# A change to a kernel

A Trainium2 kernel in Tile for eight cores. Each change is traced through the code before it is run; then its result is given, and at the end why.

## The inputs

From the reference program:

~~~python
kernel_name = 'mk_seq_postln_d1_jaxref_r8_14185c'
_drawn_inputs = setup_float32
def setup_float32(seed: int=0):
    np.random.seed(seed)
    _w = jnp.asarray
    def _L0_attn_setup():
        import jax, jax.numpy as jnp
        import numpy as np
        HIDDEN = 256
        NUM_HEADS = 16
        HEAD_SIZE = HIDDEN // NUM_HEADS
        SEQ = 256
        BATCH = 2
        def alibi_causal_bias(seq_len: int, num_heads: int) -> jnp.ndarray:
            i = jnp.arange(seq_len)[:, None]
            j = jnp.arange(seq_len)[None, :]
            dist = -(i - j).astype(jnp.float32)
            causal = jnp.where(j > i, -jnp.inf, 0.0)
            base = jnp.where(j > i, 0.0, dist) + causal
            if num_heads <= 8:
                slopes = jnp.asarray([1.0 / 2 ** k for k in range(num_heads)], jnp.float32)
            else:
                slopes = jnp.asarray([1.0 / 2 ** (k / 2) for k in range(num_heads)], jnp.float32)
            return slopes[None, :, None, None] * dist[None, None] * (j <= i)[None, None] + causal[None, None]
        key = jax.random.key(0)
        ks = jax.random.split(key, 3)
        sd = 1.0 / np.sqrt(HIDDEN)
        return {'x': jax.random.normal(ks[0], (BATCH, SEQ, HIDDEN), jnp.float32), 'Wqkv': jax.random.normal(ks[1], (HIDDEN, 3 * HIDDEN), jnp.float32) * sd, 'bqkv': jnp.zeros((3 * HIDDEN,), jnp.float32), 'Wo': jax.random.normal(ks[2], (HIDDEN, HIDDEN), jnp.float32) * sd, 'bo': jnp.zeros((HIDDEN,), jnp.float32)}
    _L0_attn_in = _L0_attn_setup()
    def _L0_ffn_setup():
        import jax, jax.numpy as jnp
        import numpy as np
        D_MODEL = 256
        D_EXPERT = 1024
        EPS = 1e-08
        def ternary_quant(w):
            scale = jnp.mean(jnp.abs(w)) + EPS
            q = jnp.clip(jnp.round(w / scale), -1.0, 1.0) * scale
            return w + jax.lax.stop_gradient(q - w)
        key = jax.random.key(0)
        k_x, k_up, k_gate, k_down = jax.random.split(key, 4)
        std_in = 1.0 / np.sqrt(D_MODEL)
        std_exp = 1.0 / np.sqrt(D_EXPERT)
        return {'x': jax.random.normal(k_x, (4, 256, D_MODEL), dtype=jnp.float32), 'W_up': jax.random.normal(k_up, (D_EXPERT, D_MODEL), dtype=jnp.float32) * std_in, 'W_gate': jax.random.normal(k_gate, (D_EXPERT, D_MODEL), dtype=jnp.float32) * std_in, 'W_down': jax.random.normal(k_down, (D_MODEL, D_EXPERT), dtype=jnp.float32) * std_exp}
    _L0_ffn_in = _L0_ffn_setup()
    _d = {'L0_attn_x': _L0_attn_in['x'], 'L0_attn_Wqkv': _L0_attn_in['Wqkv'], 'L0_attn_bqkv': _L0_attn_in['bqkv'], 'L0_attn_Wo': _L0_attn_in['Wo'], 'L0_attn_bo': _L0_attn_in['bo'], 'L0_ffn_W_up': _L0_ffn_in['W_up'], 'L0_ffn_W_gate': _L0_ffn_in['W_gate'], 'L0_ffn_W_down': _L0_ffn_in['W_down']}
    _x0 = _d['L0_attn_x']
    _d['L0_attn_x'] = jax.random.normal(jax.random.fold_in(jax.random.key(0), 1), (8, 512, 256), dtype=_x0.dtype)
    del _x0
    return _d
def setup_float32(seed=0):
    import zlib
    import numpy as np
    out = dict(_drawn_inputs(seed))
    spreads = {'L0_attn_bqkv': (0.0, 0.1), 'L0_attn_bo': (0.0, 0.1)}
    factors = {}
    for name, (base, spread) in spreads.items():
        noise = np.random.default_rng([zlib.crc32(name.encode()), seed]).standard_normal(out[name].shape)
        drawn = base * np.exp(spread * noise) if base else spread * noise
        out[name] = jnp.asarray(drawn.astype(out[name].dtype))
    for name, factor in factors.items():
        out[name] = (out[name] * factor).astype(out[name].dtype)
    return out
def setup_inputs():
    return {k: jnp.asarray(v).astype(jnp.bfloat16) for k, v in setup_float32(0).items()}
~~~

## The kernel

This version passes the check below.

~~~python
import ml_dtypes
import numpy as np
import concourse.bass as bass
from concourse import mybir
BF = mybir.dt.bfloat16
F32 = mybir.dt.float32
I32 = mybir.dt.int32
ACT = mybir.ActivationFunctionType
ALU = mybir.AluOpType
AX = mybir.AxisListType
ALL8 = ("core_a", "core_b", "hbm")
GROUP = [list(range(8))]
NH, HD, NT, D = 16, 16, 4, 256
AUG, GUARD, KROWS = 96, 64, 109
GROUPS = ((0, 4), (4, 10), (10, 16))
GAMMA = 4
def input_shard_spec():
    return {
        "L0_attn_x": (ALL8, None, None),
        "L0_ffn_W_up": (ALL8, None),
        "L0_ffn_W_gate": (ALL8, None),
        "L0_ffn_W_down": (None, ALL8),
    }
def _bf16_parts(v, n):
    parts, rest = [], np.float64(np.float32(v))
    for _ in range(n):
        p = np.float64(np.float32(rest).astype(ml_dtypes.bfloat16))
        parts.append(p)
        rest = rest - p
    return parts
def _aug_tables():
    pos = np.arange(512)
    sub = pos % 128 // 16
    qa = np.zeros((13, NH, 4, 128), np.float32)
    ka = np.zeros((13, 3, 512), np.float32)
    qg = np.zeros((28, 4, 4, 128), np.float32)
    kg = np.zeros((28, 512), np.float32)
    ka[0:3] = pos - 256
    ka[3:9] = 1.0
    for h in range(NH):
        slope4 = 4.0 * np.float32(1.0 / 2 ** (h / 2))
        for k, p in enumerate(_bf16_parts(slope4, 3)):
            qa[k, h] = p
        rest = -np.float64(slope4) * (pos - 256)
        for k in range(3):
            p = rest.astype(np.float32).astype(ml_dtypes.bfloat16).astype(np.float64)
            qa[3 + k, h] = p.reshape(4, 128)
            rest = rest - p
    for c in range(4):
        ka[9 + c] = (pos // 128 == c) & (sub >= 4)
        qa[9 + c, 4:6, c, 0:64] = -1e30
        for a in range(1, 8):
            kg[7 * c + a - 1] = (pos // 128 == c) & (sub >= a)
            qg[7 * c + a - 1, :, c, 0:16 * a] = -1e30
    bf = lambda v: v.reshape(v.shape[0], -1).astype(ml_dtypes.bfloat16)
    qa = qa.reshape(13, 4, 4, 4, 128).transpose(0, 1, 3, 2, 4)
    return bf(qa), bf(ka), bf(qg.transpose(0, 2, 1, 3)), bf(kg)
class Op:
    def __init__(self, eng, cost, prio, fn, deps=(), alloc=None, frees=()):
        self.eng, self.cost, self.prio, self.fn = eng, cost, prio, fn
        self.deps, self.alloc, self.frees = [d for d in deps if d], alloc, frees
        self.bank = self.start = self.end = None
def plan(ops, banks, hop=0.2, near=0.12, slack=0.05):
    free_at = {}
    pools = {c: {b: 0.0 for b in bs} for c, bs in banks.items()}
    left, order = list(ops), []
    while left:
        best = {}
        for op in left:
            if any(d.end is None for d in op.deps):
                continue
            eng0 = free_at.get(op.eng, 0.0)
            est = max([eng0] + [d.end + (near if d.eng == op.eng else hop) * (d.eng != "pe" or op.eng != "pe") for d in op.deps])
            if op.alloc:
                if not pools[op.alloc]:
                    continue
                est = max(est, min(pools[op.alloc].values()))
            best.setdefault(op.eng, []).append((est, op.prio, op))
        picks = []
        for cands in best.values():
            first = min(c[0] for c in cands)
            picks.append(min((c for c in cands if c[0] <= first + slack), key=lambda c: c[1]))
        est, _, op = min(picks, key=lambda c: (c[0], c[1]))
        if op.alloc:
            pool = pools[op.alloc]
            op.bank = min(pool, key=lambda k: pool[k])
            del pool[op.bank]
        op.start, op.end = est, est + op.cost
        free_at[op.eng] = op.end
        for a in op.frees:
            pools[a.alloc][a.bank] = op.end + hop
        left.remove(op)
        order.append(op)
    return order
def kernel(tc, ins, outs):
    nc = tc.nc
    x, wqkv, bqkv = ins["L0_attn_x"], ins["L0_attn_Wqkv"], ins["L0_attn_bqkv"]
    wo, bo = ins["L0_attn_Wo"], ins["L0_attn_bo"]
    wup, wgate, wdown = ins["L0_ffn_W_up"], ins["L0_ffn_W_gate"], ins["L0_ffn_W_down"]
    out = outs[0]
    qa_d, ka_d, qg_d, kg_d = [nc.inline_tensor(v, name=n) for v, n in zip(_aug_tables(), ("augq", "augk", "guardq", "guardk"))]
    rm_np = np.zeros((128, 6), np.float32)
    for r in range(6):
        rm_np[r * 16:r * 16 + 16, r] = 1.0
    rm_d = nc.inline_tensor(rm_np, name="rowmask")
    from contextlib import ExitStack
    with ExitStack() as ctx:
        const = ctx.enter_context(tc.tile_pool(name="const", bufs=1))
        work = ctx.enter_context(tc.tile_pool(name="work", bufs=2))
        ps = ctx.enter_context(tc.tile_pool(name="ps", bufs=1, space=bass.MemoryType.PSUM))
        flip = [0]
        def nexty():
            flip[0] ^= 1
            return "b5" if flip[0] else "b6"
        x_sb = const.tile([128, NT, D], BF, name="x_sb")
        tab = const.tile([128, 256], BF, name="tab")
        idn, tri = tab[:, 0:128], tab[:, 128:256]
        w_sb = const.tile([128, 2, 768], BF, name="w_sb")
        wu_n = const.tile([128, 256], BF, name="wu_n")
        wg_n = const.tile([128, 256], BF, name="wg_n")
        wd_n = const.tile([128, 2, 128], BF, name="wd_n")
        e0 = const.tile([128, 128], BF, name="e0")
        bvo = const.tile([128, 1024], BF, name="bvo")
        bcol = const.tile([128, 6], F32, name="bcol")
        rm = const.tile([128, 6], F32, name="rm")
        qk = const.tile([128, 3, 2, 512], BF, name="qk")
        qbd = const.tile([128, 4, NT, 4, 128], BF, name="qbd")
        am = const.tile([128, 3, 2], F32, name="am")
        babs = const.tile([128, 6], F32, name="babs")
        wo_sb = const.tile([128, 2, 256], BF, name="wo_sb")
        warm = const.tile([128, 512], BF, name="warm")
        ones_col = const.tile([128, 1], F32, name="ones_col")
        ones_row = const.tile([1, 128], F32, name="ones_row")
        mhalf = const.tile([128, 1], F32, name="mhalf")
        v_sb = const.tile([128, NT, NH, 17], BF, name="v_sb")
        xT = const.tile([128, 2, 512], BF, name="xT")
        E = mybir.EngineType
        pre = ctx.enter_context(ExitStack())
        pre.enter_context(tc.manual_schedule(engines={E.PE, E.DVE, E.Activation, E.Pool, E.SP}))
        wq = wqkv[:, :].rearrange("(k p) c -> p k c", p=128)
        nc.sync.dma_start(out=x_sb[:], in_=x[0].rearrange("(t p) d -> p t d", p=128))
        nc.scalar.dma_start(out=w_sb[:, :, 0:512], in_=wq[:, :, 0:512])
        nc.gpsimd.memset(idn, 1.0)
        nc.gpsimd.affine_select(idn, idn, [[-1, 128]], ALU.is_equal, 0.0, base=0, channel_multiplier=1)
        nc.vector.memset(ones_col[:], 1.0)
        nc.scalar.activation(mhalf[:], ones_col[:], ACT.Copy, scale=-0.5)
        nc.vector.memset(warm[:], 0.0)
        nc.vector.memset(bvo[:, 0:768], 0.0)
        nc.vector.memset(e0[:], 0.0)
        nc.vector.memset(e0[0:1, :], 1.0)
        nc.vector.memset(am[:], 0.0)
        nc.vector.memset(ones_row[:], 1.0)
        nc.vector.memset(qk[64:96, 0, 1, :], 0.0)
        nc.vector.memset(bvo[:, 768:1024], 0.0)
        nc.gpsimd.memset(v_sb[:, :, :, 16:17], 1.0)
        nc.gpsimd.memset(qbd[64:96, 0], 0.0)
        nc.gpsimd.memset(tri, 0.0)
        nc.gpsimd.affine_select(tri, tri, [[1, 128]], ALU.is_ge, -1e30, base=0, channel_multiplier=-1)
        bob = const.tile([128, 256], BF, name="bob")
        xb = const.tile([128, NT, D], F32, name="xb")
        nc.sync.dma_start(out=bvo[0:1, 0:768], in_=bqkv[:].rearrange("(o d) -> o d", o=1))
        nc.sync.dma_start(out=wu_n[:], in_=wup[:, :])
        nc.sync.dma_start(out=wg_n[:], in_=wgate[:, :])
        nc.sync.dma_start(out=wd_n[:], in_=wdown[:, :].rearrange("(k p) e -> p k e", p=128))
        nc.sync.dma_start(out=w_sb[:, :, 512:768], in_=wq[:, :, 512:768])
        nc.sync.dma_start(out=rm[:], in_=rm_d[:, :])
        nc.sync.dma_start(out=qk[AUG:KROWS, :, 1, :], in_=ka_d[:, :].rearrange("p (g i) -> p g i", g=3))
        nc.sync.dma_start(out=qbd[AUG:KROWS].rearrange("p t a r i -> p (t a r i)"), in_=qa_d[:, :])
        nc.sync.dma_start(out=qk[GUARD:GUARD + 28, 0, 1, :], in_=kg_d[:, :])
        nc.sync.dma_start(out=qbd[GUARD:GUARD + 28, 0].rearrange("p a r i -> p (a r i)"), in_=qg_d[:, :])
        nc.sync.dma_start(out=bob[:], in_=bo[:].partition_broadcast(128))
        nc.sync.dma_start(out=wo_sb[:], in_=wo[:, :].rearrange("(k p) c -> p k c", p=128))
        nc.sync.dma_start(out=bvo[0:1, 768:1024], in_=bo[:].rearrange("(o d) -> o d", o=1))
        wps = ps.tile([128, 512], F32, name="wps", tag="b7")
        for _ in range(5):
            nc.tensor.matmul(wps[:], lhsT=warm[:, 0:128], rhs=warm[:], start=True, stop=True)
        for half in range(2):
            tp = ps.tile([128, 2, 256], BF, name="tp", tag=nexty())
            for kt in range(2):
                for t in range(2):
                    nc.tensor.transpose(tp[:, kt, t * 128:(t + 1) * 128], x_sb[:, 2 * half + t, kt * 128:(kt + 1) * 128], idn)
            if half:
                nc.vector.tensor_copy(xT[:, :, 256:512], tp[:])
            else:
                nc.scalar.copy(xT[:, :, 0:256], tp[:])
        nc.tensor.matmul(wps[:], lhsT=warm[:, 0:128], rhs=warm[:], start=True, stop=True)
        bps = ps.tile([128, 6], F32, name="bps", tag="b4")
        for g, (h0, _) in enumerate(GROUPS):
            for which in range(2):
                n, c = 2 * g + which, which * 256
                nc.tensor.matmul(bps[0:96, n:n + 1], lhsT=bvo[:, c + 16 * h0:c + 16 * h0 + 96], rhs=e0[:, 0:1], start=True, stop=True)
        nc.vector.tensor_copy(bcol[0:96, :], bps[0:96, :])
        nc.vector.scalar_tensor_tensor(babs[0:96, :], bcol[0:96, :], -1.0, bcol[0:96, :], ALU.mult, ALU.max)
        part = const.tile([128, 3], F32, name="part")
        junk = const.tile([128, 256], BF, name="junk")
        every = const.tile([1, 8, 3], F32, name="every")
        psum_s = const.tile([1, 3], F32, name="psum_s")
        tot = const.tile([128, 3], F32, name="tot")
        scl = const.tile([128, 3], F32, name="scl")
        thr = const.tile([128, 6], F32, name="thr")
        cy = const.tile([128, 2], F32, name="cy")
        mine = const.tile([128, 768], BF, name="mine")
        tern = const.tile([128, 2, 3, 256], BF, name="tern")
        wall = const.tile([128, 8, 768], BF, name="wall")
        group = lambda h: [g for g, (h0, h1) in enumerate(GROUPS) if h0 <= h < h1][0]
        rows = lambda g: 16 * (GROUPS[g][1] - GROUPS[g][0])
        wn = (wu_n[:], wg_n[:], wd_n[:].rearrange("p k e -> p (k e)"))
        def gather(cc, n, dst, src):
            return cc.remote_dma_broadcast_einops(dst, src, remote_sem=cc.sems[n], repeat="R p f -> S p R f")
        def weight_sums():
            for m in range(3):
                nc.scalar.activation(junk[:], wn[m], ACT.Abs, accum_out=part[:, m:m + 1])
        def weight_totals():
            p3 = ps.tile([1, 3], F32, name="p3", tag="b4")
            nc.tensor.matmul(p3[:], lhsT=ones_col[:], rhs=part[:], start=True, stop=True)
            nc.vector.tensor_copy(psum_s[:], p3[:])
            with tc.collective(replica_groups=GROUP, shared_outs=[every[:]], sems=1) as cc:
                inc = gather(cc, 0, every[:], psum_s[:])
                cc.wait_inc(cc.sems[0], inc, acquire=[every[:]])
        def weight_thresholds():
            n = 1.0 / (1024 * 256)
            nc.vector.tensor_scalar(thr[:, 3:6], tot[:], -0.5 * n, -0.5e-8, ALU.mult, ALU.add)
            nc.vector.tensor_scalar(thr[:, 0:3], tot[:], 0.5 * n, 0.5e-8, ALU.mult, ALU.add)
            nc.vector.tensor_scalar(scl[:], tot[:], n, 1e-8, ALU.mult, ALU.add)
        def weight_quant(m):
            nc.vector.tensor_scalar(tern[:, 0, m, :], wn[m], thr[:, m:m + 1], None, ALU.is_gt)
            nc.vector.tensor_scalar(tern[:, 1, m, :], wn[m], thr[:, 3 + m:4 + m], -1.0, ALU.is_lt, ALU.mult)
        def weight_turn(o, m):
            o.tile = ps.tile([128, 256], F32, name="wt", tag="b%d" % o.bank)
            for k in range(2):
                for sgn in range(2):
                    nc.tensor.matmul(o.tile[:, k * 128:(k + 1) * 128], lhsT=tern[:, sgn, m, k * 128:(k + 1) * 128], rhs=idn, start=sgn == 0, stop=sgn == 1)
        pqs = {}
        def project(g):
            n = rows(g)
            for which in range(2):
                pq = pqs[g, which] = ps.tile([128, 512], F32, name="pq", tag=("b0", "b1", "b2", "b3", "b5", "b6")[2 * g + which])
                for kt in range(2):
                    a = which * 256 + 16 * GROUPS[g][0]
                    nc.tensor.matmul(pq[0:n, :], lhsT=w_sb[:, kt, a:a + n], rhs=xT[:, kt, :], start=kt == 0, stop=kt == 1)
        def keep(g):
            n = rows(g)
            for which in range(2):
                nc.scalar.activation(qk[0:n, g, which, :], pqs[g, which][0:n, :], ACT.Identity, bias=bcol[0:n, 2 * g + which:2 * g + which + 1])
        def peak(g):
            for which in range(2):
                nc.vector.tensor_reduce(am[0:rows(g), g, which:which + 1], pqs[g, which][0:rows(g), :], AX.X, ALU.max, apply_absolute_value=True)
        def spread(t, eng, heads=range(4)):
            for r in heads:
                g = group(4 * t + r)
                n, a = rows(g), 4 * t + r - GROUPS[g][0]
                eng.tensor_scalar(qbd[0:n, t, :, r, :], qk[0:n, g, 0, :].rearrange("p (a i) -> p a i", a=NT), rm[0:n, a:a + 1], None, ALU.mult)
        def values(half):
            pv = ps.tile([128, 2, 256], F32, name="pv", tag=("b0", "b1")[half])
            for k in range(2):
                t = 2 * half + k
                nc.tensor.matmul(pv[:, k, :], lhsT=e0[:], rhs=bvo[:, 512:768], start=True, stop=False)
                for kt in range(2):
                    nc.tensor.matmul(pv[:, k, :], lhsT=xT[:, kt, t * 128:(t + 1) * 128], rhs=w_sb[:, kt, 512:768], start=False, stop=kt == 1)
            return pv
        def keep_values(half, pv):
            nc.scalar.copy(v_sb[:, 2 * half:2 * half + 2, :, 0:16], pv[:].rearrange("p k (h d) -> p k h d", d=16))
        amb = const.tile([128, 3, 2], F32, name="amb")
        amp = const.tile([128, 3, 1], F32, name="amp")
        prod = const.tile([128, 3, 6], F32, name="prod")
        over = const.tile([1, 18], F32, name="over")
        flag = const.tile([1, 1], I32, name="flag")
        weight_sums()
        project(0)
        peak(0)
        keep(0)
        project(1)
        peak(1)
        keep(1)
        project(2)
        pvs = [values(half) for half in range(2)]
        peak(2)
        keep(2)
        for half in range(2):
            keep_values(half, pvs[half])
        for n in range(3):
            nc.tensor.matmul(wps[:], lhsT=warm[:, 0:128], rhs=warm[:], start=True, stop=True)
        nc.vector.tensor_tensor(amb[0:96], am[0:96], babs[0:96].rearrange("p (g w) -> p g w", w=2), ALU.add)
        nc.vector.tensor_tensor(amp[0:96], amb[0:96, :, 0:1], amb[0:96, :, 1:2], ALU.mult)
        nc.vector.tensor_tensor(prod[0:96], amp[0:96].to_broadcast([96, 3, 6]),
                                rm[0:96].rearrange("p (o r) -> p o r", o=1).to_broadcast([96, 3, 6]), ALU.mult)
        pb = ps.tile([1, 18], F32, name="pb", tag="b4")
        nc.tensor.matmul(pb[:], lhsT=ones_col[0:96], rhs=prod[0:96].rearrange("p t r -> p (t r)"), start=True, stop=True)
        spread(0, nc.vector, (0,))
        nc.vector.tensor_scalar(over[:], pb[:], 4.0 * 72.0, None, ALU.is_gt, ALU.add, accum_out=flag[:])
        spread(0, nc.vector, (1, 2, 3))
        weight_totals()
        pre.close()
        unsafe = nc.values_load(flag[0:1, 0:1], min_val=0, max_val=18)
        with tc.If(unsafe > 0, preferred_fallthrough_block=False):
            for t in range(1, 4):
                spread(t, nc.vector)
            mrow = const.tile([128, 4, KROWS], BF, name="mrow")
            ks = const.tile([128, 4, 2, 512], BF, name="ks")
            nc.vector.memset(mrow[:], 0.0)
            for t in range(4):
                for half in range(2):
                    nc.vector.tensor_copy(ks[0:KROWS, t, half, :], qk[0:KROWS, group(4 * t + 2 * half), 1, :])
            with tc.For_i(0, 4) as tv:
                qt = work.tile([128, 2048], BF, name="qt")
                kt = work.tile([128, 2, 512], BF, name="kt")
                nc.vector.tensor_copy(qt[0:KROWS, :], qbd[0:KROWS, bass.ds(tv, 1)].rearrange("p o a r i -> p (o a r i)"))
                nc.vector.tensor_copy(kt[0:KROWS], ks[0:KROWS, bass.ds(tv, 1)].rearrange("p o a i -> p (o a) i"))
                for it in range(NT):
                    n = (it + 1) * 128
                    mx = work.tile([128, 4], F32, name="mx")
                    for r in range(4):
                        sf = ps.tile([128, 512], F32, name="sf", tag="b%d" % r)
                        a = (it * 4 + r) * 128
                        nc.tensor.matmul(sf[:, 0:n], lhsT=qt[0:KROWS, a:a + 128], rhs=kt[0:KROWS, r // 2, 0:n], start=True, stop=False)
                        nc.tensor.matmul(sf[:, it * 128:n], lhsT=tri, rhs=idn, start=False, stop=True)
                        nc.vector.tensor_reduce(mx[:, r:r + 1], sf[:, 0:n], AX.X, ALU.max)
                    nc.vector.tensor_scalar(mx[:], mx[:], -1.0, None, ALU.mult)
                    for c in range(3):
                        nc.vector.tensor_copy(mrow[:, :, AUG + 6 + c], mx[:])
                        if c < 2:
                            nc.vector.tensor_tensor(mx[:], mx[:], mrow[:, :, AUG + 6 + c], ALU.subtract)
                    mt = ps.tile([128, 512], F32, name="mt", tag=nexty())
                    for r in range(4):
                        nc.tensor.matmul(mt[0:KROWS, r * 128:(r + 1) * 128], lhsT=mrow[:, r, :], rhs=idn, start=True, stop=True)
                    a = it * 512
                    nc.vector.tensor_tensor(qt[0:KROWS, a:a + 512], mt[0:KROWS, :], qt[0:KROWS, a:a + 512], ALU.add)
                nc.vector.tensor_copy(qbd[0:KROWS, bass.ds(tv, 1)].rearrange("p o a r i -> p (o a r i)"), qt[0:KROWS, :])
        recv = [const.tile([128, 8, D], BF, name=f"recv{it}") for it in range(NT)]
        late = ctx.enter_context(ExitStack())
        cc = late.enter_context(tc.collective(replica_groups=GROUP, shared_outs=[wall[:]] + [r[:] for r in recv], sems=6))
        order = [0, 1, 2, 3]
        x1 = const.tile([128, NT, D], BF, name="x1")
        ob = const.tile([128, NT, D], BF, name="ob")
        incs, ops = {}, []
        def op(*args, **kw):
            ops.append(Op(*args, **kw))
            return ops[-1]
        def bank(o, shape, dtype, name):
            o.tile = ps.tile(shape, dtype, name=name, tag="b%d" % o.bank)
            return o.tile
        def keep_warm(o, n):
            wps = bank(o, [128, 512], F32, "wps")
            for _ in range(n):
                nc.tensor.matmul(wps[:], lhsT=warm[:, 0:128], rhs=warm[:], start=True, stop=True)
        def turned(src, name, prio, dep):
            res = work.tile([128, 2, 128], BF, name=name)
            def turn(o=None):
                pt = bank(tr, [128, 2, 128], BF, "tp2")
                for k in range(2):
                    nc.tensor.transpose(pt[:, k, :], src[:, k * 128:(k + 1) * 128], idn)
            tr = op("pe", 0.14, prio, turn, [dep], alloc="P")
            cp = op("dve", 0.2, prio, lambda: nc.vector.tensor_copy(res[:], tr.tile[:]), [tr], frees=[tr])
            return res, cp
        def norm(y_op, y_ready, res, dst, prio, last):
            st = work.tile([128, 6], F32, name="st")
            mv = work.tile([128, 2], F32, name="mv")
            ve = work.tile([128, 1], F32, name="ve")
            rs = work.tile([128, 1], F32, name="rs")
            if last:
                ready, src, fr = y_ready, (lambda: y_op.tile[:]), [y_op]
            else:
                s = work.tile([128, D], F32, name="s_res")
                ready = op("dve", 0.335, prio, lambda: nc.vector.tensor_tensor(s[:], y_op.tile[:], res, ALU.add), [y_ready], frees=[y_op])
                src, fr = (lambda: s[:]), []
            a = op("dve", 0.335, prio + 0.01, lambda: nc.vector.bn_stats(st[:], src()), [ready])
            a = op("dve", 0.08, prio + 0.02, lambda: nc.vector.bn_aggr(mv[:], st[:]), [a])
            a = op("dve", 0.07, prio + 0.03, lambda: nc.vector.tensor_scalar(ve[:], mv[:, 1:2], 1e-5, None, ALU.add), [a])
            a = op("pool", 0.51, prio + 0.04, lambda: nc.gpsimd.tensor_tensor(rs[:], ve[:], mhalf[:], ALU.pow), [a])
            return op("dve", 0.45 if last else 0.32, prio + 0.05,
                      lambda: nc.vector.tensor_scalar(dst, src(), mv[:, 0:1], rs[:], ALU.subtract, ALU.mult), [a], frees=fr)
        def post(it, o_sb, ready, prio):
            last = it == order[-1]
            y = None
            if last:
                def residual():
                    bank(y, [128, D], F32, "y")
                    nc.tensor.matmul(y.tile[:], lhsT=idn, rhs=x_sb[:, it, :], start=True, stop=False)
                    nc.tensor.matmul(y.tile[:], lhsT=e0[:], rhs=bvo[:, 768:1024], start=False, stop=False)
                y = op("pe", 0.27, prio(0) - 0.5, residual, [ready], alloc="P")
            oT, c = turned(o_sb[:].rearrange("p h d -> p (h d)"), "oT", prio(0), ready)
            def project(o=None):
                if not last:
                    bank(y, [128, D], F32, "y")
                for k in range(2):
                    nc.tensor.matmul(y.tile[:], lhsT=oT[:, k, :], rhs=wo_sb[:, k, :], start=k == 0 and not last, stop=k == 1)
            pr = op("pe", 0.27, prio(1), project, [c, y], alloc=None if last else "P")
            y = y or pr
            n1 = norm(y, pr, None if last else xb_t[it], x1[:, it, :], prio(1), last)
            if not last:
                ops[-6].deps.append(xb_op[it])
            else:
                kw = op("pe", 1.6, prio(1) + 0.9, lambda: keep_warm(kw, 6), [pr], alloc="S")
                op("pe", 0.0, prio(1) + 0.91, lambda: None, [kw], frees=[kw])
            xT1, c = turned(x1[:, it, :], "x1T", prio(2), n1)
            hs, ups = [], []
            for half in range(2):
                def up(o, half, which):
                    bank(o, [128, 512], F32, "ug"[which])
                    for e in range(4):
                        for k in range(2):
                            a = (2 * which + k) * 128
                            nc.tensor.matmul(o.tile[:, e * 128:(e + 1) * 128], lhsT=wall[:, half * 4 + e, a:a + 128], rhs=xT1[:, k, :], start=k == 0, stop=k == 1)
                q = prio(3 + (0.01 if last else 1) * half)
                u = op("pe", 0.54, q, None, [c, wall_op], alloc="P")
                g = op("pe", 0.54, q + 0.1, None, [c, wall_op, u], alloc="P")
                u.fn = lambda u=u, half=half: up(u, half, 0)
                g.fn = lambda g=g, half=half: up(g, half, 1)
                ups += [u, g]
                th = work.tile([128, 512], BF, name="th", bufs=4)
                h = work.tile([128, 512], BF, name="h", bufs=4)
                ta = op("act", 0.57, q, lambda th=th, u=u: nc.scalar.activation(th[:], u.tile[:], ACT.Tanh, scale=thr[:, 0:1]), [u])
                if last:
                    gs = work.tile([128, 512], BF, name="gs")
                    hu = work.tile([128, 512], BF, name="hub")
                    ga = op("act", 0.57, q + 0.2, lambda gs=gs, g=g: nc.scalar.activation(gs[:], g.tile[:], ACT.Copy, scale=cy[:, 1:2]), [g], frees=[g])
                    a = op("dve", 0.6, q, lambda hu=hu, th=th, u=u: nc.vector.scalar_tensor_tensor(hu[:], th[:], 1.0, u.tile[:], ALU.add, ALU.mult), [ta], frees=[u])
                    a = op("dve", 0.35, q, lambda h=h, hu=hu, gs=gs: nc.vector.tensor_tensor(h[:], hu[:], gs[:], ALU.mult), [a, ga])
                else:
                    hu = work.tile([128, 512], F32, name="hu", bufs=3)
                    a = op("dve", 0.6, q, lambda hu=hu, th=th, u=u: nc.vector.scalar_tensor_tensor(hu[:], th[:], 1.0, u.tile[:], ALU.add, ALU.mult), [ta], frees=[u])
                    a = op("dve", 0.66, q, lambda h=h, hu=hu, g=g: nc.vector.scalar_tensor_tensor(h[:], hu[:], cy[:, 1:2], g.tile[:], ALU.mult, ALU.mult), [a, g], frees=[g])
                hs.append((h, a))
            def down(half):
                if half == 0:
                    bank(y2, [128, D], F32, "y")
                    if last:
                        nc.tensor.matmul(y2.tile[:], lhsT=idn, rhs=x1[:, it, :], start=True, stop=False)
                for e in range(4):
                    nc.tensor.matmul(y2.tile[:], lhsT=hs[half][0][:, e * 128:(e + 1) * 128], rhs=wall[:, half * 4 + e, 512:768],
                                     start=half == 0 and e == 0 and not last, stop=half == 1 and e == 3)
            y2 = op("pe", 0.54, prio(5), lambda: down(0), [hs[0][1]] + ups, alloc="P")
            d1 = op("pe", 0.54, prio(6), lambda: down(1), [hs[1][1], y2])
            n2 = norm(y2, d1, None if last else x1[:, it, :], ob[:, it, :], prio(6), last)
            def send():
                if last:
                    for n in range(2):
                        incs[it, n] = gather(cc, (it, 5)[n], recv[it][64 * n:64 * n + 64], ob[64 * n:64 * n + 64, it, :])
                else:
                    incs[it] = gather(cc, it, recv[it][:], ob[:, it, :])
            op("pool", 0.1, prio(6) + 0.1, send, [n2])
        steps = [(it, t, jt) for it in order for t in range(4) for jt in range(it + 1)]
        xb_t = {it: xb[:, it, :] for it in order}
        sp = {0: None}
        for t in (1, 2, 3):
            sp[t] = op("dve", 1.06, -20 + t, lambda t=t: spread(t, nc.vector))
        def scales():
            nc.vector.tensor_tensor(cy[:, 0:1], thr[:, 0:1], scl[:, 1:2], ALU.mult)
            nc.vector.tensor_tensor(cy[:, 1:2], cy[:, 0:1], scl[:, 2:3], ALU.mult)
        def totals():
            bank(tt, [128, 24], F32, "p24")
            nc.tensor.matmul(tt.tile[:], lhsT=ones_row[:], rhs=every[:].rearrange("p r f -> p (r f)"), start=True, stop=True)
        summed = op("wire", 1.5, 0, lambda: None)
        tt = op("pe", 0.1, -20, totals, [summed], alloc="P")
        tr = op("dve", 0.1, -19, lambda: nc.vector.tensor_reduce(tot[:], tt.tile[:].rearrange("p (r f) -> p f r", f=3), AX.X, ALU.add), [tt], frees=[tt])
        lim = op("dve", 0.25, -18.9, weight_thresholds, [tr])
        cps = []
        for m in range(3):
            q = op("dve", 0.4, -17.5 + 0.1 * m, lambda m=m: weight_quant(m), [lim])
            tw = op("pe", 0.28, -30 + 0.1 * m, None, [q], alloc="P")
            tw.fn = lambda tw=tw, m=m: weight_turn(tw, m)
            cps.append(op("act", 0.27, -30 + 0.1 * m, lambda tw=tw, m=m: nc.scalar.copy(mine[:, m * 256:(m + 1) * 256], tw.tile[:]), [tw], frees=[tw]))
        op("dve", 0.3, -10, scales, [lim])
        wsend = op("pool", 0.1, -10, lambda: incs.__setitem__("w", gather(cc, 4, wall[:], mine[:])), cps)
        nop = op("wire", 5.8, 0, lambda: None, [wsend])
        wall_op = op("pool", 0.1, 0, lambda: cc.wait_inc(cc.sems[4], incs["w"], acquire=[wall[:]]), [nop])
        xb_op = {}
        for n, it in enumerate(order[:-1]):
            xb_op[it] = op("pool", 0.65, 4 * n + 3,
                           lambda it=it: nc.gpsimd.tensor_tensor(xb[:, it, :], x_sb[:, it, :], bob[:], ALU.add))
        def scores(s, it, t, jt):
            bank(s, [128, 512], F32, "s")
            for r, n in ((0, 2), (2, 2)) if t == 2 else ((0, 4),):
                nc.tensor.matmul(s.tile[:, r * 128:(r + n) * 128], lhsT=qk[0:KROWS, group(4 * t + r), 1, jt * 128:(jt + 1) * 128],
                                 rhs=qbd[0:KROWS, t, it, r:r + n, :].rearrange("p r i -> p (r i)"), start=True, stop=True)
        def context(o, p, it, t, jt):
            if t == 0 and jt == 0:
                bank(o, [128, NH, 17], F32, "o_ps")
            for r in range(4):
                nc.tensor.matmul(o.tile[:, 4 * t + r, :], lhsT=p[:, r * 128:(r + 1) * 128], rhs=v_sb[:, jt, 4 * t + r, :],
                                 start=t == 0 and jt == 0 and r == 0, stop=t == 3 and jt == it and r == 3)
        o = None
        for b, (it, t, jt) in enumerate(steps):
            s = op("pe", 0.3 if t == 2 else 0.27, b - 2.2, None, [sp[t]], alloc="S")
            s.fn = lambda s=s, k=(it, t, jt): scores(s, *k)
            p = work.tile([128, 512], BF, name="p", bufs=10)
            e = op("act", 0.49, b, lambda p=p, s=s: nc.scalar.activation(p[:], s.tile[:], ACT.Exp, scale=0.25), [s], frees=[s])
            if jt == it:
                def select(p=p):
                    pr = p[:].rearrange("p (r i) -> p r i", r=4)
                    nc.gpsimd.affine_select(pr, pr, [[0, 4], [1, 128]], ALU.is_ge, 0.0, base=0, channel_multiplier=-1)
                e = op("pool", 0.58, b, select, [e])
            first = t == 0 and jt == 0
            c = op("pe", 0.11, b, None, [e, None if first else prev], alloc="O" if first else None)
            if first:
                o = c
            c.fn = lambda o=o, p=p, k=(it, t, jt): context(o, p, *k)
            prev = c
            if t == 3 and jt == it:
                rec = work.tile([128, NH, 1], F32, name="rec")
                o_sb = work.tile([128, NH, HD], BF, name="o_sb")
                def normalise(o=o, rec=rec, o_sb=o_sb):
                    nc.vector.reciprocal(rec[:], o.tile[:, :, 16:17])
                    nc.vector.tensor_tensor(o_sb[:], o.tile[:, :, 0:16], rec[:].to_broadcast([128, NH, HD]), ALU.mult)
                nn = op("dve", 0.62, -70, normalise, [c], frees=[o])
                post(it, o_sb, nn, (lambda k: k - 60) if it == order[-1] else (lambda k, b=b: b + GAMMA * (k + 1)))
        seq = plan(ops, {"S": [0, 1, 2], "O": [7], "P": [3, 4, 5, 6]})
        main = ctx.enter_context(ExitStack())
        main.enter_context(tc.manual_schedule(engines={E.PE, E.DVE, E.Activation, E.Pool}))
        if True:
            for o in seq:
                o.fn()
            for it in order[:-1]:
                cc.wait_inc(cc.sems[it], incs[it], acquire=[recv[it][:]])
            it = order[-1]
            for n in range(2):
                cc.wait_inc(cc.sems[(it, 5)[n]], incs[it, n], acquire=[recv[it][64 * n:64 * n + 64]])
        main.close()
        late.close()
        for n, it in enumerate(order[:-1]):
            eng = nc.sync if n % 2 == 0 else nc.scalar
            eng.dma_start(out=out[:, it * 128:(it + 1) * 128, :].rearrange("r p f -> p r f"), in_=recv[it][:])
        it = order[-1]
        for n in range(2):
            a = it * 128 + 64 * n
            (nc.sync, nc.scalar)[n].dma_start(out=out[:, a:a + 64, :].rearrange("r p f -> p r f"), in_=recv[it][64 * n:64 * n + 64])
~~~

## The check

Each version is built for the chip and then run in the instruction-level simulator with its race detector on. The run must end, and the outputs must be finite and agree with the reference within bounds. A version can fail by a data race, a semaphore race, a deadlock, NaN or inf, wrong values, a read of memory that it has not written, or a refusal by the build. The simulator fills memory that was never written with NaN and refuses most reads of bytes that still belong to an earlier tile. Tile gives a tile its slot at its first write; tiles of one tag take their slots in the order in which the code first writes them, while other ready work may be reordered; a deadlock over slots is found when the kernel is built.

## Change 1, to the kernel above

~~~diff
--- before.py
+++ after.py
@@ -11,7 +11,7 @@
 ALL8 = ("core_a", "core_b", "hbm")
 GROUP = [list(range(8))]
 NH, HD, NT, D = 16, 16, 4, 256
-AUG, GUARD, KROWS = 96, 64, 109
+AUG, GUARD = 96, 64
 GROUPS = ((0, 4), (4, 10), (10, 16))
 GAMMA = 4
 def input_shard_spec():
@@ -31,10 +31,10 @@
 def _aug_tables():
     pos = np.arange(512)
     sub = pos % 128 // 16
-    qa = np.zeros((13, NH, 4, 128), np.float32)
-    ka = np.zeros((13, 3, 512), np.float32)
-    qg = np.zeros((28, 4, 4, 128), np.float32)
-    kg = np.zeros((28, 512), np.float32)
+    qa = np.zeros((32, NH, 4, 128), np.float32)
+    ka = np.zeros((32, 3, 512), np.float32)
+    qg = np.zeros((32, 4, 4, 128), np.float32)
+    kg = np.zeros((32, 512), np.float32)
     ka[0:3] = pos - 256
     ka[3:9] = 1.0
     for h in range(NH):
@@ -53,7 +53,7 @@
             kg[7 * c + a - 1] = (pos // 128 == c) & (sub >= a)
             qg[7 * c + a - 1, :, c, 0:16 * a] = -1e30
     bf = lambda v: v.reshape(v.shape[0], -1).astype(ml_dtypes.bfloat16)
-    qa = qa.reshape(13, 4, 4, 4, 128).transpose(0, 1, 3, 2, 4)
+    qa = qa.reshape(32, 4, 4, 4, 128).transpose(0, 1, 3, 2, 4)
     return bf(qa), bf(ka), bf(qg.transpose(0, 2, 1, 3)), bf(kg)
 class Op:
     def __init__(self, eng, cost, prio, fn, deps=(), alloc=None, frees=()):
@@ -150,10 +150,8 @@
         nc.vector.memset(e0[0:1, :], 1.0)
         nc.vector.memset(am[:], 0.0)
         nc.vector.memset(ones_row[:], 1.0)
-        nc.vector.memset(qk[64:96, 0, 1, :], 0.0)
         nc.vector.memset(bvo[:, 768:1024], 0.0)
         nc.gpsimd.memset(v_sb[:, :, :, 16:17], 1.0)
-        nc.gpsimd.memset(qbd[64:96, 0], 0.0)
         nc.gpsimd.memset(tri, 0.0)
         nc.gpsimd.affine_select(tri, tri, [[1, 128]], ALU.is_ge, -1e30, base=0, channel_multiplier=-1)
         bob = const.tile([128, 256], BF, name="bob")
@@ -164,10 +162,10 @@
         nc.sync.dma_start(out=wd_n[:], in_=wdown[:, :].rearrange("(k p) e -> p k e", p=128))
         nc.sync.dma_start(out=w_sb[:, :, 512:768], in_=wq[:, :, 512:768])
         nc.sync.dma_start(out=rm[:], in_=rm_d[:, :])
-        nc.sync.dma_start(out=qk[AUG:KROWS, :, 1, :], in_=ka_d[:, :].rearrange("p (g i) -> p g i", g=3))
-        nc.sync.dma_start(out=qbd[AUG:KROWS].rearrange("p t a r i -> p (t a r i)"), in_=qa_d[:, :])
-        nc.sync.dma_start(out=qk[GUARD:GUARD + 28, 0, 1, :], in_=kg_d[:, :])
-        nc.sync.dma_start(out=qbd[GUARD:GUARD + 28, 0].rearrange("p a r i -> p (a r i)"), in_=qg_d[:, :])
+        nc.sync.dma_start(out=qk[AUG:128, :, 1, :], in_=ka_d[:, :].rearrange("p (g i) -> p g i", g=3))
+        nc.sync.dma_start(out=qbd[AUG:128].rearrange("p t a r i -> p (t a r i)"), in_=qa_d[:, :])
+        nc.sync.dma_start(out=qk[GUARD:GUARD + 32, 0, 1, :], in_=kg_d[:, :])
+        nc.sync.dma_start(out=qbd[GUARD:GUARD + 32, 0].rearrange("p a r i -> p (a r i)"), in_=qg_d[:, :])
         nc.sync.dma_start(out=bob[:], in_=bo[:].partition_broadcast(128))
         nc.sync.dma_start(out=wo_sb[:], in_=wo[:, :].rearrange("(k p) c -> p k c", p=128))
         nc.sync.dma_start(out=bvo[0:1, 768:1024], in_=bo[:].rearrange("(o d) -> o d", o=1))
@@ -217,11 +215,19 @@
             with tc.collective(replica_groups=GROUP, shared_outs=[every[:]], sems=1) as cc:
                 inc = gather(cc, 0, every[:], psum_s[:])
                 cc.wait_inc(cc.sems[0], inc, acquire=[every[:]])
+        def weight_scales():
+            p24 = ps.tile([128, 24], F32, name="p24", tag="b2")
+            nc.tensor.matmul(p24[:], lhsT=ones_row[:], rhs=every[:].rearrange("p r f -> p (r f)"), start=True, stop=True)
+            return p24
+        def weight_total(p24):
+            nc.vector.tensor_reduce(tot[:], p24[:].rearrange("p (r f) -> p f r", f=3), AX.X, ALU.add)
         def weight_thresholds():
             n = 1.0 / (1024 * 256)
-            nc.vector.tensor_scalar(thr[:, 3:6], tot[:], -0.5 * n, -0.5e-8, ALU.mult, ALU.add)
-            nc.vector.tensor_scalar(thr[:, 0:3], tot[:], 0.5 * n, 0.5e-8, ALU.mult, ALU.add)
-            nc.vector.tensor_scalar(scl[:], tot[:], n, 1e-8, ALU.mult, ALU.add)
+            nc.gpsimd.tensor_scalar(thr[:, 3:6], tot[:], -0.5 * n, -0.5e-8, ALU.mult, ALU.add)
+            nc.gpsimd.tensor_scalar(thr[:, 0:3], tot[:], 0.5 * n, 0.5e-8, ALU.mult, ALU.add)
+            nc.gpsimd.tensor_scalar(scl[:], tot[:], n, 1e-8, ALU.mult, ALU.add)
+            nc.gpsimd.tensor_tensor(cy[:, 0:1], thr[:, 0:1], scl[:, 1:2], ALU.mult)
+            nc.gpsimd.tensor_tensor(cy[:, 1:2], cy[:, 0:1], scl[:, 2:3], ALU.mult)
         def weight_quant(m):
             nc.vector.tensor_scalar(tern[:, 0, m, :], wn[m], thr[:, m:m + 1], None, ALU.is_gt)
             nc.vector.tensor_scalar(tern[:, 1, m, :], wn[m], thr[:, 3 + m:4 + m], -1.0, ALU.is_lt, ALU.mult)
@@ -269,6 +275,7 @@
         project(0)
         peak(0)
         keep(0)
+        weight_totals()
         project(1)
         peak(1)
         keep(1)
@@ -278,6 +285,7 @@
         keep(2)
         for half in range(2):
             keep_values(half, pvs[half])
+        p24 = weight_scales()
         for n in range(3):
             nc.tensor.matmul(wps[:], lhsT=warm[:, 0:128], rhs=warm[:], start=True, stop=True)
         nc.vector.tensor_tensor(amb[0:96], am[0:96], babs[0:96].rearrange("p (g w) -> p g w", w=2), ALU.add)
@@ -288,31 +296,32 @@
         nc.tensor.matmul(pb[:], lhsT=ones_col[0:96], rhs=prod[0:96].rearrange("p t r -> p (t r)"), start=True, stop=True)
         spread(0, nc.vector, (0,))
         nc.vector.tensor_scalar(over[:], pb[:], 4.0 * 72.0, None, ALU.is_gt, ALU.add, accum_out=flag[:])
+        weight_total(p24)
+        weight_thresholds()
         spread(0, nc.vector, (1, 2, 3))
-        weight_totals()
         pre.close()
         unsafe = nc.values_load(flag[0:1, 0:1], min_val=0, max_val=18)
         with tc.If(unsafe > 0, preferred_fallthrough_block=False):
             for t in range(1, 4):
                 spread(t, nc.vector)
-            mrow = const.tile([128, 4, KROWS], BF, name="mrow")
+            mrow = const.tile([128, 4, 128], BF, name="mrow")
             ks = const.tile([128, 4, 2, 512], BF, name="ks")
             nc.vector.memset(mrow[:], 0.0)
             for t in range(4):
                 for half in range(2):
-                    nc.vector.tensor_copy(ks[0:KROWS, t, half, :], qk[0:KROWS, group(4 * t + 2 * half), 1, :])
+                    nc.vector.tensor_copy(ks[:, t, half, :], qk[:, group(4 * t + 2 * half), 1, :])
             with tc.For_i(0, 4) as tv:
                 qt = work.tile([128, 2048], BF, name="qt")
                 kt = work.tile([128, 2, 512], BF, name="kt")
-                nc.vector.tensor_copy(qt[0:KROWS, :], qbd[0:KROWS, bass.ds(tv, 1)].rearrange("p o a r i -> p (o a r i)"))
-                nc.vector.tensor_copy(kt[0:KROWS], ks[0:KROWS, bass.ds(tv, 1)].rearrange("p o a i -> p (o a) i"))
+                nc.vector.tensor_copy(qt[:, :], qbd[:, bass.ds(tv, 1)].rearrange("p o a r i -> p (o a r i)"))
+                nc.vector.tensor_copy(kt[:], ks[:, bass.ds(tv, 1)].rearrange("p o a i -> p (o a) i"))
                 for it in range(NT):
                     n = (it + 1) * 128
                     mx = work.tile([128, 4], F32, name="mx")
                     for r in range(4):
                         sf = ps.tile([128, 512], F32, name="sf", tag="b%d" % r)
                         a = (it * 4 + r) * 128
-                        nc.tensor.matmul(sf[:, 0:n], lhsT=qt[0:KROWS, a:a + 128], rhs=kt[0:KROWS, r // 2, 0:n], start=True, stop=False)
+                        nc.tensor.matmul(sf[:, 0:n], lhsT=qt[:, a:a + 128], rhs=kt[:, r // 2, 0:n], start=True, stop=False)
                         nc.tensor.matmul(sf[:, it * 128:n], lhsT=tri, rhs=idn, start=False, stop=True)
                         nc.vector.tensor_reduce(mx[:, r:r + 1], sf[:, 0:n], AX.X, ALU.max)
                     nc.vector.tensor_scalar(mx[:], mx[:], -1.0, None, ALU.mult)
@@ -322,10 +331,10 @@
                             nc.vector.tensor_tensor(mx[:], mx[:], mrow[:, :, AUG + 6 + c], ALU.subtract)
                     mt = ps.tile([128, 512], F32, name="mt", tag=nexty())
                     for r in range(4):
-                        nc.tensor.matmul(mt[0:KROWS, r * 128:(r + 1) * 128], lhsT=mrow[:, r, :], rhs=idn, start=True, stop=True)
+                        nc.tensor.matmul(mt[:, r * 128:(r + 1) * 128], lhsT=mrow[:, r, :], rhs=idn, start=True, stop=True)
                     a = it * 512
-                    nc.vector.tensor_tensor(qt[0:KROWS, a:a + 512], mt[0:KROWS, :], qt[0:KROWS, a:a + 512], ALU.add)
-                nc.vector.tensor_copy(qbd[0:KROWS, bass.ds(tv, 1)].rearrange("p o a r i -> p (o a r i)"), qt[0:KROWS, :])
+                    nc.vector.tensor_tensor(qt[:, a:a + 512], mt[:, :], qt[:, a:a + 512], ALU.add)
+                nc.vector.tensor_copy(qbd[:, bass.ds(tv, 1)].rearrange("p o a r i -> p (o a r i)"), qt[:, :])
         recv = [const.tile([128, 8, D], BF, name=f"recv{it}") for it in range(NT)]
         late = ctx.enter_context(ExitStack())
         cc = late.enter_context(tc.collective(replica_groups=GROUP, shared_outs=[wall[:]] + [r[:] for r in recv], sems=6))
@@ -443,36 +452,25 @@
         xb_t = {it: xb[:, it, :] for it in order}
         sp = {0: None}
         for t in (1, 2, 3):
-            sp[t] = op("dve", 1.06, -20 + t, lambda t=t: spread(t, nc.vector))
-        def scales():
-            nc.vector.tensor_tensor(cy[:, 0:1], thr[:, 0:1], scl[:, 1:2], ALU.mult)
-            nc.vector.tensor_tensor(cy[:, 1:2], cy[:, 0:1], scl[:, 2:3], ALU.mult)
-        def totals():
-            bank(tt, [128, 24], F32, "p24")
-            nc.tensor.matmul(tt.tile[:], lhsT=ones_row[:], rhs=every[:].rearrange("p r f -> p (r f)"), start=True, stop=True)
-        summed = op("wire", 1.5, 0, lambda: None)
-        tt = op("pe", 0.1, -20, totals, [summed], alloc="P")
-        tr = op("dve", 0.1, -19, lambda: nc.vector.tensor_reduce(tot[:], tt.tile[:].rearrange("p (r f) -> p f r", f=3), AX.X, ALU.add), [tt], frees=[tt])
-        lim = op("dve", 0.25, -18.9, weight_thresholds, [tr])
+            sp[t] = op("dve", 1.06, -20 + 2 * t, lambda t=t: spread(t, nc.vector))
         cps = []
         for m in range(3):
-            q = op("dve", 0.4, -17.5 + 0.1 * m, lambda m=m: weight_quant(m), [lim])
+            q = op("dve", 0.4, -17.5 + 0.1 * m, lambda m=m: weight_quant(m))
             tw = op("pe", 0.28, -30 + 0.1 * m, None, [q], alloc="P")
             tw.fn = lambda tw=tw, m=m: weight_turn(tw, m)
             cps.append(op("act", 0.27, -30 + 0.1 * m, lambda tw=tw, m=m: nc.scalar.copy(mine[:, m * 256:(m + 1) * 256], tw.tile[:]), [tw], frees=[tw]))
-        op("dve", 0.3, -10, scales, [lim])
         wsend = op("pool", 0.1, -10, lambda: incs.__setitem__("w", gather(cc, 4, wall[:], mine[:])), cps)
         nop = op("wire", 5.8, 0, lambda: None, [wsend])
         wall_op = op("pool", 0.1, 0, lambda: cc.wait_inc(cc.sems[4], incs["w"], acquire=[wall[:]]), [nop])
         xb_op = {}
         for n, it in enumerate(order[:-1]):
             xb_op[it] = op("pool", 0.65, 4 * n + 3,
-                           lambda it=it: nc.gpsimd.tensor_tensor(xb[:, it, :], x_sb[:, it, :], bob[:], ALU.add))
+                           lambda it=it: nc.gpsimd.tensor_tensor(xb[:, it, :], x_sb[:, it, :], bob[:], ALU.add), [wsend])
         def scores(s, it, t, jt):
             bank(s, [128, 512], F32, "s")
             for r, n in ((0, 2), (2, 2)) if t == 2 else ((0, 4),):
-                nc.tensor.matmul(s.tile[:, r * 128:(r + n) * 128], lhsT=qk[0:KROWS, group(4 * t + r), 1, jt * 128:(jt + 1) * 128],
-                                 rhs=qbd[0:KROWS, t, it, r:r + n, :].rearrange("p r i -> p (r i)"), start=True, stop=True)
+                nc.tensor.matmul(s.tile[:, r * 128:(r + n) * 128], lhsT=qk[:, group(4 * t + r), 1, jt * 128:(jt + 1) * 128],
+                                 rhs=qbd[:, t, it, r:r + n, :].rearrange("p r i -> p (r i)"), start=True, stop=True)
         def context(o, p, it, t, jt):
             if t == 0 and jt == 0:
                 bank(o, [128, NH, 17], F32, "o_ps")
~~~

### Trace

1. Hunks in order.
 - `KROWS` goes.
 - The four tables grow to 32 rows, and the `qa` reshape becomes 32.
 - The zero memsets of `qk[64:96, 0, 1, :]` and `qbd[64:96, 0]` go. Four table DMAs now write `AUG:128` and `GUARD:GUARD + 32`.
 - `weight_scales` (PSUM tag b2) and `weight_total` are new. `weight_thresholds` moves from `nc.vector` to `nc.gpsimd` and also writes `cy`.
 - `weight_totals()` moves after `keep(0)`. `weight_scales` follows `keep_values`. `weight_total` and `weight_thresholds` follow `over`.
 - The If branch uses 128 rows, and `mrow` becomes [128, 4, 128].
 - In the plan, the ops `summed`, `tt`, `tr`, `lim` and `scales` go. `sp[t]` gets priority -20+2t, `weight_quant` loses its dep, and each `xb_op` gains dep `wsend`. `scores` contracts over 128 rows.

2. Table shapes. `qa` (32,16,4,128) reshapes to (32,4,4,4,128), flat 32 x 8192. `qbd[AUG:128]` is 32 partitions x 4·4·4·128 = 8192. `ka` is 32 x 1536, against `qk[AUG:128, :, 1, :]` with 3·512 = 1536. `qg` is 32 x 2048, against `qbd[64:96, 0]` with 4·4·128 = 2048. `kg` is 32 x 512, against 512. All match.

3. Does the 128-row contraction read a byte nobody wrote?
 - `qk[:, 0, 1]`: `keep(0)` writes rows 0:64 (GROUPS[0] has 4 heads), the guard DMA rows 64:96, the aug DMA rows 96:128.
 - `qk[:, 1, 1]` and `qk[:, 2, 1]`: `keep` writes 0:96 (6 heads each), aug 96:128.
 - `qbd[:, 0]`: `spread(0)` covers heads 0..3, all group 0, rows 0:64; guard 64:96, aug 96:128.
 - `qbd[:, 1]`: heads 4..7 are group 1, rows 0:96. t=2: heads 8, 9 in group 1 and 10, 11 in group 2, n=96 for both. t=3: group 2, n=96.
 - Every row has a writer, so the removed memsets leave no hole.

4. Values in the new rows. Table rows 13..31 (partitions 109..127) and guard rows 28..31 (partitions 92..95) come from `np.zeros` and are never assigned: the loops stop at index 9+3=12 and 7·3+6=27. They contribute 0·0. The maximum rows `AUG + 6 + c` = 102..104 still meet `ka[3:9] = 1.0`, with `qa` rows 6..8 zero until the branch fills them.

5. Branch operands. `mrow[:, r, :]` is 128x128 as lhsT, `mt` is 128x512 fp32, one bank, and the add reads `qt[:, a:a + 512]`. `mrow` is memset whole, and `ks` copies all 128 rows, shown written in step 3. Legal; `mrow` grows by 152 bytes per partition, a small sum.

6. PSUM tag b4. First writes in order: `bps`, `p3`, `pb`. `p3` needs `bps` released by the `bcol` copy, earlier on DVE. `pb` needs `p3` released by the `psum_s` copy, which on DVE sits before `peak(1)` and `prod`. The `p3` matmul waits for `part`, from `weight_sums`, first in that ACT stretch. No wait points backwards.

7. PSUM tag b2. Project(1) with which=0 takes "b2" (index 2), and `p24` is next. Its readers `peak(1)` and `keep(1)` are issued on DVE and ACT before `peak(2)` and `keep(2)`, and need only project(1). The `p24` matmul also needs `every`. `weight_total(p24)` is the only reader, before the If reuses b2 for `sf`.

8. Could the earlier collective stall in a circle? Pool sends `psum_s` and waits on `cc.sems[0]` with `acquire=[every[:]]`. PE then runs project(1), project(2), values, `p24`. Pool's next work, `weight_thresholds`, waits for `tot` on DVE, which waits for `p24`, which waits for the Pool wait already past. `psum_s` depends on no remote data, so every core sends. What `tc.collective` emits on entry and exit is not printed.

9. New Pool operands. `tot`, `thr`, `scl` and `cy` are fp32 SBUF; `p24` in PSUM is read by DVE, not Pool. The PSUM page of the Trainium skill bars GpSimd from PSUM, and nothing here crosses that. The chain thr → cy stays on one engine and column-wise in the same partitions, so each core reads only its own 16; dependencies between them are generated besides. Arithmetic and constants are the same.

10. Names left dangling? `lim`, `tr`, `tt`, `scales`, `summed` have no remaining user (`tr` inside `turned` is local). `KROWS` is gone from every printed use. `weight_quant` reads `thr`, written in `pre`, so its missing plan dep costs no ordering. `ops[-6]` in `post` is still the residual add, since `norm` appends six ops.

11. Does the new plan order deadlock over `p` (bufs=10)? Later sp[2] and sp[3] let exps run ahead.
 - DVE: sp1 ends 1.06, quants 2.26, sp2 3.32, sp3 4.38.
 - Scores: steps 0, 4, 5 at 0, 0.27, 0.54; 12 at 1.16; step 1 at 1.94, then `tw1` and `tw2` are slotted in; 6, 7 near 2.8 and 3.0; 2 at 3.93, 8 at 4.42, 3 at 4.91.
 - ACT order: 0, 4, 5, 12, three copies, 1, 6, 7, 2, 8, 3, 9, 10, 11, 13, 14. Exactly, the first copy precedes exp 1 and so do the other two.
 - At exp 3, live tiles not freed by contexts 0..2 are 4, 5, 12, 6, 7, 8: six, below ten.

12. Second half of that cycle: a PE score queued before context 4 that needs an exp waiting on context 4. Select 3 ends near 7.3 on Pool with the xb adds interleaved, context 3 near 7.7 (score 14 stands before it on PE), normalise about 7.9 to 8.6, context 4 about 8.76. Exp 13 makes ten live (4, 5, 12, 6..11, 13), once context 3 has freed step 3. Exp 14 needs context 4. Scores 15 and 16 need the banks of exps 11 and 13; score 17 needs exp 14, whose bank frees in the plan near 8.83, after context 4. The queue order therefore holds, by a margin of about 0.07 in plan units.

13. xb and wsend. `xb_op` waits for `wsend`, `cps`, `tw`; `tw` takes P banks near 1.7 to 2.8, before any `post` op exists to hold one. The wait on `sems[4]` comes on Pool after the send.

14. Weighing. No unwritten read, bank clash or illegal operand was found. The riskiest new access is the 128-row read in `scores`, closed by the DMAs into `qk[AUG:128, :, 1, :]`, `qbd[AUG:128]` and the 32-row guards. The residual risk is the slot margin of step 12 and the unseen collective entry. A pass is forecast.

Verdict before the run: it passes the check (chance of passing: 85 in 100).

### Result

The version passed the check.

## Why change 1 passed

A near version deadlocked:

~~~text
concourse.bass_interp.DeadlockException: Deadlock detected!
Tile p3_218 (needed by I-219, InstMatmult from kernel.py::215) is waiting for a slot of tag 'b7' of pool 'ps' (bufs=1); all of that tag's slots are held by wps_161.
If the tiles on a line above must be live at the same time, raise bufs= for their tag or give some of them another tag.
Core 0, ins I-220, InstTensorCopy from kernel.py::216 deadlocked waiting for instruction I-219, InstMatmult from kernel.py::215 to complete in instruction I-220
Core 0, ins I-224, InstRemoteDMABroadcastHostgenTriggerAnt from kernel.py::209 deadlocked waiting for instruction I-220, InstTensorCopy from kernel.py::216 to complete in instruction I-224
[cut]
~~~

From that version to this one (the hunks that bear on the fault; 9 others are left out):

~~~diff
--- before.py
+++ after.py
@@ -212,5 +210,5 @@
                 nc.scalar.activation(junk[:], wn[m], ACT.Abs, accum_out=part[:, m:m + 1])
         def weight_totals():
-            p3 = ps.tile([1, 3], F32, name="p3", tag="b7")
+            p3 = ps.tile([1, 3], F32, name="p3", tag="b4")
             nc.tensor.matmul(p3[:], lhsT=ones_col[:], rhs=part[:], start=True, stop=True)
             nc.vector.tensor_copy(psum_s[:], p3[:])
@@ -219,6 +217,8 @@
                 cc.wait_inc(cc.sems[0], inc, acquire=[every[:]])
         def weight_scales():
-            p24 = ps.tile([128, 24], F32, name="p24", tag="b4")
+            p24 = ps.tile([128, 24], F32, name="p24", tag="b2")
             nc.tensor.matmul(p24[:], lhsT=ones_row[:], rhs=every[:].rearrange("p r f -> p (r f)"), start=True, stop=True)
+            return p24
+        def weight_total(p24):
             nc.vector.tensor_reduce(tot[:], p24[:].rearrange("p (r f) -> p f r", f=3), AX.X, ALU.add)
         def weight_thresholds():
@@ -286,4 +286,5 @@
         for half in range(2):
             keep_values(half, pvs[half])
+        p24 = weight_scales()
         for n in range(3):
             nc.tensor.matmul(wps[:], lhsT=warm[:, 0:128], rhs=warm[:], start=True, stop=True)
@@ -294,8 +295,8 @@
         pb = ps.tile([1, 18], F32, name="pb", tag="b4")
         nc.tensor.matmul(pb[:], lhsT=ones_col[0:96], rhs=prod[0:96].rearrange("p t r -> p (t r)"), start=True, stop=True)
-        weight_scales()
-        weight_thresholds()
         spread(0, nc.vector, (0,))
         nc.vector.tensor_scalar(over[:], pb[:], 4.0 * 72.0, None, ALU.is_gt, ALU.add, accum_out=flag[:])
+        weight_total(p24)
+        weight_thresholds()
         spread(0, nc.vector, (1, 2, 3))
         pre.close()
~~~

The riskiest spot is the moved `weight_totals()`. It now runs after `keep(0)`, before the last `wps` matmuls of `for n in range(3):`, so `wps` still holds b7. The queue order is fixed by `tc.manual_schedule`.

`p3` stays safe through `tag="b4"`: `bps` is released by the `bcol` copy, issued earlier on DVE. `pb` then takes b4 after the `psum_s` copy, issued before `peak(1)` and `prod`.

The near version put `p3` in b7. Its message names the pair: `p3_218` waits for a slot of tag 'b7' held by `wps_161`. The p3 matmul stands ahead of the last `wps` matmuls on PE, and `wps` cannot be released before them. I-220, the `psum_s` copy, and I-224, the broadcast, wait behind it. The rule, bufs=1 with the slot held until the tile's last use, comes from the message and the code.

A second cycle in the near version is likely (not run separately; the message is cut). Its `p24` needed b4 from `pb`, whose reader `over` followed p24's reduce on DVE. Here `tag="b2"` takes the slot that project(1)'s first `pq` leaves, which `peak(1)` and `keep(1)` release, and `weight_total(p24)` follows `over`. The 128-row contraction is covered too: `keep`, `spread` and the 32-row table DMAs write every row.

On a chip. No chip run of this version is shown, and a pass in the simulator leaves that open.

The trace in hindsight. The forecast was right. Steps 6 and 7 decided it, by following b4 and b2; no step noted that `wps` still holds b7 at the moved call.

Step 7 "need only project(1)": `keep(1)` also reads `bcol`, copied earlier, so the close stands.

Step 8 "the Pool wait already past": `cc.wait_inc` executes nothing by default and holds no engine; later users of `every`, here the p24 matmul, wait.

Step 13 "The wait on `sems[4]` comes on Pool after the send": again nothing waits on Pool; readers of `wall` do.

Steps 11 and 12 rest on hand-run plan times, and the ten live tiles add up. The pass settles their slot doubt and step 8's collective entry for the simulator, not the 0.07 margin.

To carry over. When a call that allocates a bufs=1 PSUM tile moves earlier under a manual schedule, check that the last use of the tag's current holder is still issued before it, and that no reader that releases the slot is queued behind the new tile's own reader.
